# A change to a kernel

A Trainium2 kernel in raw Bass. Each change is traced through the code before it is run; then its result is given, and at the end why.

## The inputs

From the reference program:

~~~python
kernel_name = 'mk_adj_seq_d1_adj_512_18ca49'
_drawn_inputs = setup_inputs
def setup_inputs(seed: int = 0):
    np.random.seed(seed)
    _w = jnp.asarray
    def _rec_inputs():
        import jax
        import jax.numpy as jnp
        _gk = jax.random.key(seed)
        x = -0.0005207 + 1.001 * jax.random.normal(jax.random.fold_in(_gk, 1), (8192, 512), jnp.float32)
        _a = jax.random.bernoulli(jax.random.fold_in(_gk, 2), 0.00195312, (8192, 8192))
        adj = _a.astype(jnp.int32)
        return x, adj
    x, adj = _rec_inputs()
    def _L0_gnn_setup():
        import jax, jax.numpy as jnp
        import numpy as np
        N, DIM = (4096, 512)
        F_OUT = DIM // 8
        HID = int(DIM * 2.0)
        ALPHA = 0.2
        MASK_VAL = -9000000000000000.0
        def _layernorm(x, g, b, eps=1e-05):
            mu = x.mean(-1, keepdims=True)
            var = ((x - mu) ** 2).mean(-1, keepdims=True)
            return (x - mu) * jax.lax.rsqrt(var + eps) * g + b
        key = jax.random.key(seed)
        ks = jax.random.split(key, 8)
        x = jax.random.normal(ks[0], (N, DIM), jnp.float32)
        adj = jax.random.randint(ks[1], (N, N), 0, 2, jnp.int32)
        W = jax.random.normal(ks[2], (DIM, F_OUT), jnp.float32) * 0.1
        a = jax.random.normal(ks[3], (2 * F_OUT, 1), jnp.float32) * 0.1
        fc_w = jax.random.normal(ks[4], (DIM, F_OUT), jnp.float32) * 0.1
        fc_b = jnp.zeros((DIM,), jnp.float32)
        ln1_g = jnp.ones((DIM,), jnp.float32)
        ln1_b = jnp.zeros((DIM,), jnp.float32)
        ln2_g = jnp.ones((DIM,), jnp.float32)
        ln2_b = jnp.zeros((DIM,), jnp.float32)
        fc1_w = jax.random.normal(ks[5], (HID, DIM), jnp.float32) * 0.05
        fc1_b = jnp.zeros((HID,), jnp.float32)
        fc2_w = jax.random.normal(ks[6], (DIM, HID), jnp.float32) * 0.05
        fc2_b = jnp.zeros((DIM,), jnp.float32)
        return dict(x=x, adj=adj, W=W, a=a, fc_w=fc_w, fc_b=fc_b, ln1_g=ln1_g, ln1_b=ln1_b, ln2_g=ln2_g, ln2_b=ln2_b, fc1_w=fc1_w, fc1_b=fc1_b, fc2_w=fc2_w, fc2_b=fc2_b)
    _L0_gnn_all = _L0_gnn_setup()
    _L0_gnn_in = {k: v for k, v in _L0_gnn_all.items() if k in ('W', 'a', 'fc_w', 'fc_b', 'ln1_g', 'ln1_b', 'ln2_g', 'ln2_b', 'fc1_w', 'fc1_b', 'fc2_w', 'fc2_b', )}
    del _L0_gnn_all
    return {
        "x": x,
        "adj": adj,
        "L0_gnn_W": _L0_gnn_in["W"],
        "L0_gnn_a": _L0_gnn_in["a"],
        "L0_gnn_fc_w": _L0_gnn_in["fc_w"],
        "L0_gnn_fc_b": _L0_gnn_in["fc_b"],
        "L0_gnn_ln1_g": _L0_gnn_in["ln1_g"],
        "L0_gnn_ln1_b": _L0_gnn_in["ln1_b"],
        "L0_gnn_ln2_g": _L0_gnn_in["ln2_g"],
        "L0_gnn_ln2_b": _L0_gnn_in["ln2_b"],
        "L0_gnn_fc1_w": _L0_gnn_in["fc1_w"],
        "L0_gnn_fc1_b": _L0_gnn_in["fc1_b"],
        "L0_gnn_fc2_w": _L0_gnn_in["fc2_w"],
        "L0_gnn_fc2_b": _L0_gnn_in["fc2_b"],
    }
def setup_inputs(seed=0):
    import zlib
    import numpy as np
    out = dict(_drawn_inputs(seed))
    spreads = {'L0_gnn_fc_b': (0.0, 0.1),
     'L0_gnn_ln1_g': (1.0, 0.2),
     'L0_gnn_ln1_b': (0.0, 0.1),
     'L0_gnn_ln2_g': (1.0, 0.2),
     'L0_gnn_ln2_b': (0.0, 0.1),
     'L0_gnn_fc1_b': (0.0, 0.1),
     'L0_gnn_fc2_b': (0.0, 0.1)}
    factors = {}
    for name, (base, spread) in spreads.items():
        noise = np.random.default_rng([zlib.crc32(name.encode()), seed]).standard_normal(out[name].shape)
        drawn = base * np.exp(spread * noise) if base else spread * noise
        out[name] = jnp.asarray(drawn.astype(out[name].dtype))
    for name, factor in factors.items():
        out[name] = (out[name] * factor).astype(out[name].dtype)
    return out
~~~

## The kernel

This version passes the check below. Parts that the changes do not touch are left out, as marked.

~~~python
from contextlib import ExitStack
import concourse.bass as bass
from concourse import mybir
F32 = mybir.dt.float32
F32R = mybir.dt.float32r
BF16 = mybir.dt.bfloat16
I32 = mybir.dt.int32
I8 = mybir.dt.int8
U8 = mybir.dt.uint8
U32 = mybir.dt.uint32
FP8 = mybir.dt.float8e4
ALU = mybir.AluOpType
ACT = mybir.ActivationFunctionType
AX_X = mybir.AxisListType.X
RMAX = bass.bass_isa.ReduceOp.max
P = 128
Q = 32
SLOPE = 0.2
EPS = 1e-5
HEADROOM = 48.0
EDGE_BYTE = 0x40
EDGE_WORD = 0x40404040
class Steps:
    def __init__(self, eng, sem, before):
        self.eng, self.sem, self.n = eng, sem, before
    def did(self, ins):
        ins.then_inc(self.sem, 1)
        self.n = self.n + 1
    def wait(self):
        self.eng.wait_ge(self.sem, self.n)
def in_register(eng, value):
    return value if isinstance(value, int) else eng.snap(value)
def gat_layer(nc, x, adj, W, a, fc_wT, fc_b, ln1_g, ln1_b, ln2_g, ln2_b, fc1_wT, fc1_b, fc2_wT, fc2_b, out):
    N, D = x.shape
    F = W.shape[1]
    HID = fc1_wT.shape[1]
    KC = D // P
    HC = HID // P
    C1 = F + 1
    PART = 3 * C1
    NB = N // 512
    SUB = 4
    NBL = 16
    STG = 4
    QC = N // 4
    NT = N // P
    RING = 2
    BYTES = 2
    CR = 4
    def w_chunks(j):
        return range(j, j + 1) if j < 12 else range(2 * j - 12, min(2 * j - 10, 16))
    def act_chunks(n, b):
        return range(3 if isinstance(n, int) and n == 0 else 1 if b in (3, 4, 5) else 2, 4)
    EV = 14
    assert D == 512 and F == 64 and HID == 1024 and N == 8192
    s_dram = nc.dram_tensor("f_src_rows", [1, N], F32).ap()
    with ExitStack() as ctx:
        def sb(name, shape, dt):
            return ctx.enter_context(nc.sbuf_tensor(name, shape, dt))
        def sem(name):
            return ctx.enter_context(nc.semaphore(name))
        uv = sb("uv", [P, NT, 2 * PART], BF16)
        w1h = sb("w1h", [P, KC, HID], F32R)
        w1l = sb("w1l", [P, KC, HID], F32R)
        w2h = sb("w2h", [P, HC, D], F32R)
        w2l = sb("w2l", [P, HC, D], F32R)
# ... lines 67 to 72 left out
        xrows = sb("xrows", [P, SUB, D], F32)
        work = sb("work", [P, 2080], F32)
        xnext = sb("xnext", [P, 2, D], F32)
# ... lines 76 to 82 left out
        hT = sb("hT", [P, SUB * P], F32R)
        biases = sb("biases", [P, 2, D], F32)
        ident = sb("ident", [P, P], F32)
        ones = sb("ones", [P, P], F32)
# ... lines 87 to 93 left out
        b1c = sb("b1c", [P, HC], F32)
        lnc = sb("lnc", [P, 4, KC], F32)
        stat = sb("stat", [P, 4, 6], F32)
        mv = sb("mv", [P, 2, 4, 2], F32)
# ... lines 98 to 106 left out
        acc = ctx.enter_context(nc.psum_tensor("acc", [P, SUB, 512], F32))
        rowp = ctx.enter_context(nc.psum_tensor("rowp", [P, 2, 512], F32))
        turn = ctx.enter_context(nc.psum_tensor("turn", [P, 2, 512], F32))
        whs = edges[:, :, :].bitcast(F32).rearrange("p a b -> p (a b)").rearrange("p (t f) -> p t f", f=F)
        xin = [
            adj_ring[:, 0, :].bitcast(F32), adj_ring[:, 1, :].bitcast(F32),
            xrows[:, :, :].rearrange("p a b -> p (a b)"), work[:, 0:2048],
        ]
        xT = signs[:, :, :].bitcast(F32)
# ... lines 116 to 135 left out
        const_landed = sem("const_landed")
        late_landed = sem("late_landed")
        const_made = sem("const_made")
        prep_step = sem("prep_step")
# ... lines 140 to 163 left out
        fc_high = sem("fc_high")
        x_biased = sem("x_biased")
        out_biased = sem("out_biased")
        piece_landed = [sem(f"piece_landed{i}") for i in range(RING)]
        bytes_ready = sem("bytes_ready")
# ... lines 169 to 178 left out
        fc_done = sem("fc_done")
        x1_done = sem("x1_done")
        bn_done = sem("bn_done")
        aggr_done = sem("aggr_done")
        xhat2_ready = sem("xhat2_ready")
        var2_step = sem("var2_step")
        rstd2_ready = sem("rstd2_ready")
        h2_turned = sem("h2_turned")
        h2h_ready = sem("h2h_ready")
        h2l_ready = sem("h2l_ready")
        fc1_done = sem("fc1_done")
        gelu_done = sem("gelu_done")
        m_ready = sem("m_ready")
        fc2_done = sem("fc2_done")
        out_added = sem("out_added")
        stored = [sem(f"stored{i}") for i in range(2)]
        x_landed = sem("x_landed")
        w_landed = [sem(f"w_landed{i}") for i in range(4)]
        w_scaled = sem("w_scaled")
        w_high = sem("w_high")
        w_low = sem("w_low")
        c1_done = sem("c1_done")
        c1_ready = sem("c1_ready")
        CONSTS = 16 * 6
        block = ctx.enter_context(nc.Block())
        @block.sync
        def _(sp):
            def load_xin(b, u, quarters=(0, 1)):
                for q in quarters:
                    sp.dma_start(xin[u][Q * q:Q * q + Q, :],
                                 x[bass.ds(QC * q + P * b, P), :].rearrange("(p k) d -> p (k d)", k=4))\
                      .then_inc(xin_landed[u], 16)
            load_xin(0, 0)
            sp.dma_start(wraw, W.rearrange("(c p) f -> p c f", p=P)).then_inc(const_landed, 16)
            sp.dma_start(a_bc, a.to_broadcast([P, 2 * F])).then_inc(const_landed, 16)
            for i, v in enumerate((ln1_g, ln1_b, ln2_g, ln2_b)):
                sp.dma_start(lnc[:, i, :], v).then_inc(const_landed, 16)
            for u in range(1, 4):
                load_xin(u, u)
            sp.dma_start(b1c[:], fc1_b).then_inc(late_landed, 16)
            for i, v in enumerate((fc_b, fc2_b)):
                sp.dma_start(biases[:, i, :], v.to_broadcast([P, D])).then_inc(late_landed, 16)
            for h in range(2):
                sp.dma_start(fcs[F * h:F * h + F, :], fc_wT).then_inc(late_landed, 16)
            with sp.Fori(1, 4) as i:
                for u in range(4):
                    used = in_register(sp, 16 * i + (4 * u - 12))
# ... lines 226 to 233 left out
            def load_srows(n):
                sp.dma_start(srows[:, n % 2, :], s_dram[0:1, bass.ds(n * 512, 512)].to_broadcast([P, 512]))\
                  .then_inc(srow_landed, 16)
            load_srows(0)
            def load_piece(n, i):
                for q in (0, 1):
                    col = QC * q + 512 * (i // SUB)
                    sp.dma_start(adj_ring[Q * q:Q * q + Q, i % RING, :].rearrange("r (g c) -> r g c", g=4),
                                 adj[bass.ds(n * 512 + (i % SUB) * P, P), col:col + 512]
                                 .rearrange("(g r) c -> r g c", r=Q)).then_inc(piece_landed[i % RING], 16)
            def load_w(j):
                src = fc1_wT[P * (j // 2):P * (j // 2) + P, 512 * (j % 2):512 * (j % 2) + 512] if j < 8 \
                    else fc2_wT[P * (j - 8):P * (j - 8) + P, :]
                sp.dma_start(xrows[:, j % 4, :], src).then_inc(w_landed[j % 4], 16)
            for i in range(8):
                if i >= RING:
# ... lines 250 to 254 left out
            def load_x(m, p):
                sp.dma_start(xnext[:, :, :],
                             x[bass.ds(m * 512 + p * 256, 256), :].rearrange("(t p) d -> p t d", p=P))\
                  .then_inc(x_landed, 16)
            def store(m, p):
                sp.dma_start(out[bass.ds(m * 512 + p * 256, 256), :].rearrange("(t p) d -> p t d", p=P),
                             xrows[:, 2 * p:2 * p + 2, :]).then_inc(stored[p], 16)
            def ahead(n, j, last=False):
                if not (last and j >= 8):
                    due = in_register(sp, 16 * n + (j + 9 - RING))
                    sp.wait_ge(bytes_ready, due)
                    load_piece(n + (j + 8) // 16, (j + 8) % 16)
                if j == 4 and not last:
                    made = in_register(sp, 32 * n + 2)
                    sp.wait_ge(mask_step, made)
                    load_srows(n + 1)
            for j in range(16):
                ahead(0, j)
                for c in w_chunks(j - 1) if j else ():
                    if c < 12:
                        sp.wait_ge(w_low, c + 1)
                        load_w(c + 4)
            load_x(0, 0)
            def iteration(n, first=False, last=False):
                for j in range(16):
                    ahead(n, j, last)
                    if j == 2 and not first:
                        due = in_register(sp, 2 * n - 3)
                        sp.wait_ge(out_added, due)
                        store(n - 2, 0)
                    if j == 6:
                        due = in_register(sp, 4 * n - 2)
                        sp.wait_ge(x1_done, due)
                        load_x(n - 1, 1)
                    if j == 10 and not first:
                        due = in_register(sp, 2 * n - 2)
                        sp.wait_ge(out_added, due)
                        store(n - 2, 1)
                    if j == 13:
                        due = in_register(sp, 4 * n)
                        sp.wait_ge(x1_done, due)
                        load_x(n, 0)
            iteration(1, first=True)
            with sp.Fori(2, NB - 1) as n:
                iteration(n)
            iteration(NB - 1, last=True)
            sp.wait_ge(out_added, 2 * NB - 3)
            store(NB - 2, 0)
            sp.wait_ge(x1_done, 4 * NB - 2)
            load_x(NB - 1, 1)
            for p in range(2):
                if p:
                    sp.wait_ge(out_added, 2 * NB - 1)
                    store(NB - 1, 0)
                sp.wait_ge(out_added, 2 * NB - 2 + 2 * p)
                store(NB - 2 + p, 1)
            for p in range(2):
                sp.wait_ge(stored[p], 16 * NB)
        @block.gpsimd
        def _(pool):
# ... lines 315 to 320 left out
                               pattern=[[-1, P]], channel_multiplier=1).then_inc(const_made, 1)
            def inverse_of(b, s, used):
                pool.wait_ge(stats_done, b + 1)
                if used:
                    pool.wait_ge(xhat_act, 2 * b - 2)
                pool.tensor_tensor(rstd[:, s, :], mv[:, s, :, 1], eps[:], ALU.add)
                pool.tensor_tensor(shift[:, s, :], mv[:, s, :, 0], minus[:], ALU.mult).then_inc(var_step, 1)
                pool.wait_ge(var_step, 2 * b + 1)
                pool.tensor_tensor(rstd[:, s, :], rstd[:, s, :], mhalf[:], ALU.pow).then_inc(var_step, 1)
                pool.wait_ge(var_step, 2 * b + 2)
                pool.tensor_tensor(shift[:, s, :], shift[:, s, :], rstd[:, s, :], ALU.mult).then_inc(rstd_ready, 1)
            for b in range(2):
                inverse_of(b, b, False)
            with pool.Fori(1, NBL // 2) as i:
                for s in range(2):
                    inverse_of(2 * i + s, s, True)
            pool.wait_ge(table_step, 1)
            pool.partition_all_reduce(dmax[:, 1:2], dmax[:, 0:1], P, RMAX).then_inc(dmax_ready, 1)
            def scale_w(j):
                pool.wait_ge(c1_done, j + 1)
                pool.tensor_tensor(xrows[:, j % 4, :], xrows[:, j % 4, :],
                                   lnc[:, 2, j // 2:j // 2 + 1].to_broadcast([P, D]), ALU.mult).then_inc(w_scaled, 1)
            scale_w(0)
            for j in range(16):
                if j < 7:
                    scale_w(j + 1)
                pool.wait_ge(w_high, j + 1)
                hi, lo = (w1h, w1l) if j < 8 else (w2h, w2l)
                c, cols = (j // 2, slice(512 * (j % 2), 512 * (j % 2) + 512)) if j < 8 else (j - 8, slice(0, D))
                pool.tensor_tensor(lo[:, c, cols], xrows[:, j % 4, :], hi[:, c, cols].bitcast(F32), ALU.subtract)\
                    .then_inc(w_low, 1)
            def bias_x(m, p):
                pool.wait_ge(x_landed, 32 * m + (16 * p + 16))
                pool.tensor_tensor(xnext[:], xnext[:], biases[:, 0:1, :].to_broadcast([P, 2, D]), ALU.add)\
                    .then_inc(x_biased, 1)
            def layer_norm(m, p):
                for t in range(2):
                    h = 2 * p + t
                    pool.wait_ge(aggr_done, 4 * m + (h + 1))
                    pool.tensor_tensor(rstd2[:, t:t + 1], mv2[:, t, 1:2], eps[:, 0:1], ALU.add).then_inc(var2_step, 1)
                    pool.wait_ge(var2_step, 4 * m + (h + 1))
                    pool.tensor_tensor(rstd2[:, t:t + 1], rstd2[:, t:t + 1], mhalf[:, 0:1], ALU.pow)\
                        .then_inc(rstd2_ready, 1)
                pool.wait_ge(xhat2_ready, 4 * m + (2 * p + 2))
                xr = xrows[:, 2 * p:2 * p + 2, :]
                pool.tensor_tensor(xr, xr, biases[:, 1:2, :].to_broadcast([P, 2, D]), ALU.add).then_inc(out_biased, 1)
            pool.wait_ge(late_landed, 16 * 5)
            bias_x(0, 0)
            with pool.Fori(0, NB - 1) as m:
                layer_norm(m, 0)
                bias_x(m, 1)
                layer_norm(m, 1)
                bias_x(m + 1, 0)
            layer_norm(NB - 1, 0)
            bias_x(NB - 1, 1)
            layer_norm(NB - 1, 1)
        @block.scalar
        def _(act):
            def load_xin(b, u):
                for q in (2, 3):
                    act.dma_start(xin[u][Q * q:Q * q + Q, :],
                                  x[bass.ds(QC * q + P * b, P), :].rearrange("(p k) d -> p (k d)", k=4))\
                       .then_inc(xin_landed[u], 16)
            def load_piece(n, i):
                for q in (2, 3):
                    col = QC * q + 512 * (i // SUB)
                    act.dma_start(adj_ring[Q * q:Q * q + Q, i % RING, :].rearrange("r (g c) -> r g c", g=4),
                                  adj[bass.ds(n * 512 + (i % SUB) * P, P), col:col + 512]
                                  .rearrange("(g r) c -> r g c", r=Q)).then_inc(piece_landed[i % RING], 16)
            for u in range(4):
                load_xin(u, u)
            act.wait_ge(const_made, 1)
            act.activation(c1[:, 0:4], mhalf[:], ACT.Exp).then_inc(exp_table, 1)
            def move_xT(b, k):
                act.wait_ge(x_turned, 4 * b + (k + 1))
                act.activation(xT[:, k, :], turn[:, k % 2, :], ACT.Copy).then_inc(xT_ready, 1)
            def piece(b, u, first=False, more=True):
                act.wait_ge(rstd_ready, b + 1)
                for k in (2, 3):
                    xt = xin[u][:, D * k:D * k + D]
                    act.activation(xt, xt, ACT.Identity, scale=rstd[:, u % 2, k:k + 1], bias=shift[:, u % 2, k:k + 1])\
                       .then_inc(xhat_act, 1)
                if first:
                    act.wait_ge(prep_sums, 1)
                for k in range(4):
                    move_xT(b, k)
                if more:
                    load_xin(b + 4, u)
            for u in range(4):
                piece(u, u, first=(u == 0))
            with act.Fori(1, 3) as i:
                for u in range(4):
                    piece(4 * i + u, u)
# ... lines 414 to 418 left out
            act.activation(u_tab[:, :, 0], d_tab[:], ACT.Exp, bias=dmax[:, 2:3])
            act.activation(u_tab[:, :, 1], d_tab[:], ACT.Exp, scale=SLOPE, bias=dmax[:, 3:4]).then_inc(exps_done, 1)
            def parts(st):
                for t in range(2):
                    for v in range(2):
                        act.wait_ge(uv_rest, 6 * st + 2 * t + v + 1)
                        c = PART * v + C1 * t
                        act.activation(uv[:, 16 * st:16 * st + 16, c:c + C1], uf[v], ACT.Copy).then_inc(uv_part, 1)
            def load_next(n, i, last=False):
                if not (last and i + RING >= 16):
                    done = in_register(act, 16 * n + (i + 1))
                    act.wait_ge(bytes_ready, done)
                    load_piece(n + (i + RING) // 16, (i + RING) % 16)
            def to_bytes(n, i):
                slot, at = i % RING, i % BYTES
                act.wait_ge(piece_landed[slot], 64 * (8 * n + (i // RING + 1)))
                if not (isinstance(n, int) and n * 16 + i < BYTES):
                    act.wait_ge(turned, 16 * n + (i + 1 - BYTES))
                act.activation(byte_ring[:, at, :].bitcast(I8), adj_ring[:, slot, :], ACT.Sign, scale=-1.0, bias=0.5)\
                   .then_inc(bytes_ready, 1)
            def take_signs(n, b):
                if b == 0:
                    act.wait_ge(srow_landed, 16 * n + 16)
                if not (isinstance(n, int) and 16 * n + b < CR):
                    act.wait_ge(masks_used, 16 * n + (b + 1 - CR))
                    act.sem_inc(signs_begun, 1)
                for k in act_chunks(n, b):
                    last = act.activation(sbi[:, b % CR, :, k], srows[:, n % 2, :], ACT.Sign,
                                          bias=d_tab[:, 4 * b + k:4 * b + k + 1])
                last.then_inc(act_signs, 1)
# ... lines 449 to 452 left out
            parts(2)
            load_next(0, 0)
            load_next(0, 1)
            to_bytes(0, 2)
            to_bytes(0, 3)
            take_signs(0, 0)
            load_next(0, 2)
            load_next(0, 3)
            take_signs(0, 1)
            act.wait_ge(table_step, 8)
            act.activation(ab_tab[:], ab_tab[:], ACT.Exp).then_inc(exps_done, 1)
            take_signs(0, 2)
            act.activation(rstd[:, 0, :], mhalf[:], ACT.Gelu)
            to_bytes(0, 4)
            to_bytes(0, 5)
            parts(3)
            load_next(0, 4)
            def split_high(j):
                if j < 8:
                    act.wait_ge(w_scaled, j + 1)
                    high = w1h[:, j // 2, 512 * (j % 2):512 * (j % 2) + 512]
                else:
                    act.wait_ge(w_landed[j % 4], 16 * (j // 4 + 1))
                    high = w2h[:, j - 8, :]
                act.activation(high, xrows[:, j % 4, :], ACT.Copy).then_inc(w_high, 1)
            def move_hT(m, of=turn[:, 1, :]):
                act.wait_ge(h_turned, m + 1)
                act.activation(hT[:], of, ACT.Copy).then_inc(hT_ready, 1)
            def move_h2(m, p, t, of=turn[:, 1, :]):
                act.wait_ge(h2_turned, 4 * m + (2 * p + t + 1))
                act.activation(h2h[:, p, :, P * t:P * t + P], of.rearrange("p (c i) -> p c i", c=KC), ACT.Copy)\
                   .then_inc(h2h_ready, 1)
            def gelu(m, p, h, of=turn[:, 0, :]):
                act.wait_ge(fc1_done, 16 * m + (8 * p + h + 1))
                act.activation(m_f[:, h % 2, :], of[:, 0:256], ACT.Gelu, bias=c1[:, h:h + 1])
                act.activation(m_h[:, h % 2, :], of[:, 0:256], ACT.Gelu, bias=c1[:, h:h + 1])\
                   .then_inc(gelu_done, 1)
            def gelu_of_slot(n, j, halves):
                if j < 8 and halves > 1:
                    gelu(n - 2, 1, j)
                if j >= 8 and halves > 0:
                    gelu(n - 1, 0, j - 8)
            def chain(m, j):
                if j == 4:
                    move_hT(m)
                if j in (7, 8):
                    move_h2(m, 0, j - 7)
                if j in (14, 15):
                    move_h2(m, 1, j - 14)
            def slot(n, j, halves=2, last=False):
                if j >= 1:
                    gelu_of_slot(n, j - 1, halves)
                if halves:
                    chain(n - 1, j)
                if not (last and j >= 13):
                    take_signs(n + (j + 3) // 16, (j + 3) % 16)
                if not (last and j >= 11):
                    load_next(n + (j + 5) // 16, (j + 5) % 16, last)
                if not (last and j >= 10):
                    to_bytes(n + (j + 6) // 16, (j + 6) % 16)
                if j == 15:
                    gelu_of_slot(n, 15, halves)
            for j in range(16):
                slot(0, j, halves=0)
                for c in w_chunks(j):
                    split_high(c)
            act.wait_ge(c1_ready, 1)
            for j in range(16):
                slot(1, j, halves=1)
            with act.Fori(2, NB - 1) as n:
                for j in range(16):
                    slot(n, j)
            for j in range(16):
                slot(NB - 1, j, last=True)
            m = NB - 1
            for j in range(8):
                if j == 3:
# ... lines 530 to 540 left out
        def _(pe):
# ... lines 542 to 546 left out
            def project_x(b, u, k):
                pe.wait_ge(xT_ready, 4 * b + (k + 1))
                for c in range(KC):
                    mm = pe.matmul(rowp[:, u % 2, 66 * k:66 * k + 66], xT[:, k, P * c:P * c + P], wx[:, c, :],
                                   start=(k == 0 and c == 0), stop=(c == KC - 1), skip_group_check=True)
                if k == 3:
                    mm.then_inc(wh_done, 1)
            def piece(b, u, before):
                for k in range(4):
                    if k < 2:
                        pe.wait_ge(xhat_done, 2 * b + (k + 1))
                    else:
                        pe.wait_ge(xhat_act, 2 * b + (k - 1))
                    for c in range(KC):
# ... lines 561 to 570 left out
            for u in range(1, 4):
                piece(u, u, True)
            with pe.Fori(1, 4) as i:
                for u in range(4):
                    piece(4 * i + u, u, True)
# ... lines 576 to 599 left out
            def turn_h(m, to=turn[:, 1, :]):
                pe.wait_ge(evac_step, EV * m + EV)
                if not (isinstance(m, int) and m == 0):
                    pe.wait_ge(h2l_ready, 4 * m)
                for s in range(SUB):
                    mm = pe.transpose(to[:, P * s:P * s + P], hcat[:, s, :].bitcast(F32), ident[:])
                mm.then_inc(h_turned, 1)
            def fc(m, p, t, to=turn[:, 1, :]):
                if p == 0 and t == 0:
                    pe.wait_ge(hT_ready, m + 1)
                if p == 1 and t == 0:
                    pe.wait_ge(h2l_ready, 4 * m + 2)
                if t:
                    pe.wait_ge(x1_done, 4 * m + (2 * p + 1))
                rows = hT[:, P * (2 * p + t):P * (2 * p + t) + P]
                pe.matmul(to, rows, fch[:], start=True, stop=False)
                pe.matmul(to, rows, fcl[:], start=False, stop=True).then_inc(fc_done, 1)
            def turn_h2(m, p, t, to=turn[:, 1, :]):
                pe.wait_ge(xhat2_ready, 4 * m + (2 * p + t + 1))
                if t == 0:
                    pe.wait_ge(x1_done, 4 * m + (2 * p + 2))
                else:
                    pe.wait_ge(h2l_ready, 4 * m + (2 * p + 1))
                for c in range(KC):
                    mm = pe.transpose(to[:, P * c:P * c + P], xhat[:, t, P * c:P * c + P], ident[:])
                mm.then_inc(h2_turned, 1)
            def fc1(m, p, h, to=turn[:, 0, :], free=0):
                if h == 0:
                    pe.wait_ge(h2l_ready, 4 * m + (2 * p + 2))
                if not (isinstance(m, int) and m == 0 and p == 0 and h == 0):
                    pe.wait_ge(gelu_done, 16 * m + (8 * p + h - free))
                for c in range(KC):
                    w, wl = w1h[:, c, P * h:P * h + P], w1l[:, c, P * h:P * h + P]
                    pe.matmul(to[:, 0:256], w, h2h[:, p, c, :], start=(c == 0), stop=False)
                    pe.matmul(to[:, 0:256], w, h2l[:, p, c, :], start=False, stop=False)
                    mm = pe.matmul(to[:, 0:256], wl, h2h[:, p, c, :], start=False, stop=(c == KC - 1))
                mm.then_inc(fc1_done, 1)
            def fc2(m, p, h):
                pe.wait_ge(m_ready, 16 * m + (8 * p + h + 1))
                if h == 0 and not (isinstance(m, int) and m == 0 and p == 0):
                    pe.wait_ge(out_added, 2 * m + p)
                for t in range(2):
                    hi, lo = m_h[:, h % 2, P * t:P * t + P], m_l[:, h % 2, P * t:P * t + P]
                    pe.matmul(rowp[:, t, :], hi, w2h[:, h, :], start=(h == 0), stop=False)
                    pe.matmul(rowp[:, t, :], hi, w2l[:, h, :], start=False, stop=False)
                    mm = pe.matmul(rowp[:, t, :], lo, w2h[:, h, :], start=False, stop=(h == HC - 1))
                if h == HC - 1:
                    mm.then_inc(fc2_done, 1)
            def chain(m, j):
                if j == 3:
                    turn_h(m)
                if j in (4, 5):
                    fc(m, 0, j - 4)
                if j in (6, 7):
                    turn_h2(m, 0, j - 6)
                if j in (11, 12):
                    fc(m, 1, j - 11)
                if j in (13, 14):
                    turn_h2(m, 1, j - 13)
            def slot(n, j, halves=2):
                if j:
                    attend(n, j)
                if halves:
                    chain(n - 1, j)
                if j < 8 and halves > 1:
                    fc1(n - 2, 1, j)
                if j >= 8:
                    fc1(n - 1, 0, j - 8)
                if j == 0 and halves > 1:
                    fc2(n - 2, 0, 7)
                if 1 <= j < 9 and halves > 1:
                    fc2(n - 2, 1, j - 1)
                if j >= 9:
                    fc2(n - 1, 0, j - 9)
                if j == 0:
                    attend(n, j)
            def fc1_bias(j):
                pe.wait_ge(w_landed[j % 4], 16 * (j // 4 + 1))
                for i in range(4):
                    h = 4 * (j % 2) + i
                    mm = pe.matmul(rowp[:, 0, h:h + 1], xrows[:, j % 4, P * i:P * i + P], lnc[:, 3, j // 2:j // 2 + 1],
                                   start=(j == 0 and i == 0), stop=(j >= 6), skip_group_check=True)
                mm.then_inc(c1_done, 1)
            for b in range(16):
                if 1 <= b <= 8:
                    fc1_bias(b - 1)
                attend(0, b)
            pe.wait_ge(c1_ready, 1)
            pe.wait_ge(w_low, 16)
            for j in range(16):
                slot(1, j, halves=1)
# ... lines 691 to 724 left out
        def _(dve):
            def stats(b, i, u):
                dve.wait_ge(xin_landed[u], 64 * i + 64)
                for k in range(4):
                    last = dve.bn_stats(stat[:, k, :], xin[u][:, D * k:D * k + D])
                last.then_inc(stats_step, 1)
                dve.wait_ge(stats_step, b + 1)
                dve.sem_inc(aggr_begun, 1)
                for k in range(4):
                    last = dve.bn_aggr(mv[:, u % 2, k, :], stat[:, k, :])
                last.then_inc(stats_done, 1)
                dve.wait_ge(stats_done, b + 1)
# ... lines 737 to 754 left out
            def normalise(b, u):
                dve.wait_ge(rstd_ready, b + 1)
                for k in range(2):
                    xt = xin[u][:, D * k:D * k + D]
                    dve.tensor_scalar(xt, xt, mv[:, u % 2, k, 0:1], rstd[:, u % 2, k:k + 1], ALU.subtract, ALU.mult)\
                       .then_inc(xhat_done, 1)
            def keep_wh(b, u):
                dve.wait_ge(wh_done, b + 1)
                got = rowp[:, u % 2, 0:264].rearrange("p (k f) -> p k f", k=4)
                dve.tensor_tensor(whs[:, bass.ds(4 * b, 4), :], got[:, :, 0:F],
                                  crow[:, 0:F].unsqueeze(1).to_broadcast([P, 4, F]), ALU.add)
                dve.tensor_scalar(s_tab[:, bass.ds(4 * b, 4)], got[:, :, F], crow[:, F:F + 1], None, ALU.add)
                dve.tensor_scalar(d_tab[:, bass.ds(4 * b, 4)], got[:, :, F + 1], crow[:, F + 1:F + 2], None,
                                  ALU.add).then_inc(wh_ready, 1)
            def split_fc():
                dve.wait_ge(late_landed, 16 * 5)
                dve.tensor_copy(fch[:], fcs).then_inc(fc_high, 1)
                dve.wait_ge(fc_high, 1)
                dve.tensor_tensor(fcl[:], fcs, fch[:].bitcast(F32), ALU.subtract)
            for u in range(4):
# ... lines 775 to 779 left out
                if u:
                    keep_wh(u - 1, u - 1)
            with dve.Fori(1, 3) as i:
                for u in range(4):
                    b = 4 * i + u
# ... lines 785 to 796 left out
            tab.did(dve.tensor_reduce(dmax[:, 0:1], d_tab[:], AX_X, ALU.max))
            tab.did(dve.tensor_scalar(nd_tab[:], d_tab[:], -1.0, None, ALU.mult))
            dve.wait_ge(dmax_ready, 1)
            tab.did(dve.tensor_scalar(dmax[:, 2:3], dmax[:, 1:2], -1.0, HEADROOM, ALU.mult, ALU.add))
            tab.did(dve.tensor_scalar(dmax[:, 3:4], dmax[:, 1:2], -SLOPE, HEADROOM, ALU.mult, ALU.add))
            def uv_rows(st):
                for t in range(3):
                    for v in range(2):
                        us = u_tab[:, 16 * st:16 * st + 16, v:v + 1]
                        if t == 0:
                            dve.tensor_copy(uf[v][:, :, F:C1], us)
                            dve.tensor_tensor(uf[v][:, :, 0:F], whs[:, 16 * st:16 * st + 16, :],
                                              us.to_broadcast([P, 16, F]), ALU.mult).then_inc(uv_rest, 1)
                        else:
                            c = PART * v + C1 * (t - 1)
                            dve.wait_ge(uv_part, 4 * st + 2 * t + v - 1)
                            rest = uf[v] if t == 1 else uv[:, 16 * st:16 * st + 16, c + C1:c + 2 * C1]
                            dve.tensor_tensor(rest, uf[v], uv[:, 16 * st:16 * st + 16, c:c + C1], ALU.subtract)\
                               .then_inc(uv_rest, 1)
                dve.wait_ge(uv_rest, 6 * st + 6)
            def row_tables():
                dve.wait_ge(s_turned, 1)
                tab.did(dve.tensor_scalar(t_tab, turn[:, 0, 0:NT], dmax[:, 1:2], None, ALU.add))
                tab.wait()
                tab.did(dve.scalar_tensor_tensor(lt_tab, t_tab, SLOPE, t_tab, ALU.mult, ALU.max))
                tab.wait()
                tab.did(dve.tensor_tensor(ab_tab[:, :, 0], t_tab, lt_tab, ALU.subtract))
                tab.did(dve.scalar_tensor_tensor(ab_tab[:, :, 1], t_tab, SLOPE, lt_tab, ALU.mult, ALU.subtract))
                tab.did(dve.tensor_reduce(wsum[:], turn[:, 1, :].rearrange("p (t f) -> p f t", f=F), AX_X, ALU.add))
            def turn_piece(n, i):
                st = i // SUB
                dve.wait_ge(bytes_ready, 16 * n + (i + 1))
                if i % SUB == 0 and not (isinstance(n, int) and 16 * n + 4 * st < 8):
                    dve.wait_ge(masks_used, 16 * n + (4 * st - 4))
                g = 4 * (i % SUB)
                dst = edges[:, st % 2, :].rearrange("p (b g r) -> p g b r", b=4, r=Q)[:, g:g + 4, :, :]
                dve.transpose(dst, byte_ring[:, i % BYTES, :].bitcast(U32).rearrange("p (g b w) -> p g b w", g=4, b=4))\
                   .then_inc(turned, 1)
            def own_signs(n, b):
                if not (isinstance(n, int) and 16 * n + b < CR):
                    dve.wait_ge(masks_used, 16 * n + (b + 1 - CR))
                if b == 0:
                    dve.wait_ge(srow_landed, 16 * n + 16)
                for k in range(act_chunks(n, b).start):
                    last = dve.tensor_scalar(sbu[:, b % CR, :, k], srows[:, n % 2, :], nd_tab[:, 4 * b + k:4 * b + k + 1],
                                             float(EDGE_BYTE), ALU.is_lt, ALU.mult)
                last.then_inc(dve_signs, 1)
            def masks(n, b):
# ... lines 845 to 855 left out
            def sum_parts(m):
                ev = Steps(dve, evac_step, EV * m)
                dve.wait_ge(masks_used, 16 * m + 16)
                for s in range(SUB):
                    ev.did(dve.tensor_reduce(red[:, s, :, :], accp[:, s, :, :, :], AX_X, ALU.add))
            def attention_rows(m, half):
                ev = Steps(dve, evac_step, EV * m + (SUB + 5 * half))
                none, total, inverse = den[:, 0, :], den[:, 1, :], den[:, 2, :]
                if half:
                    ev.wait()
                    ev.did(dve.tensor_tensor(hp, none.unsqueeze(2).to_broadcast([P, SUB, F]),
                                             wsum[:].unsqueeze(1).to_broadcast([P, SUB, F]), ALU.mult))
                    ev.wait()
                    ev.did(dve.tensor_tensor(num[:, :, 0:F], num[:, :, 0:F], hp, ALU.add))
                    ev.wait()
                    ev.did(dve.tensor_tensor(hp, num[:, :, 0:F], inverse.unsqueeze(2).to_broadcast([P, SUB, F]),
                                             ALU.mult))
                    ev.wait()
                    ev.did(dve.tensor_copy(hcat[:, :, 0:F], hp))
                    ev.wait()
                    ev.did(dve.tensor_tensor(hcat[:, :, F:2 * F], hp, hcat[:, :, 0:F].bitcast(F32), ALU.subtract))
                    return
                ev.wait()
                ab = ab_tab[:, bass.ds(4 * m, 4), :].unsqueeze(3).to_broadcast([P, SUB, 2, C1])
                ev.did(dve.tensor_tensor(red, red, ab, ALU.mult))
                ev.wait()
                ev.did(dve.tensor_tensor(num, red[:, :, 0, :], red[:, :, 1, :], ALU.add))
                ev.wait()
                ev.did(dve.tensor_scalar(none, num[:, :, F], 0.0, None, ALU.is_equal))
                ev.wait()
                ev.did(dve.scalar_tensor_tensor(total, none, float(N), num[:, :, F], ALU.mult, ALU.add))
                ev.wait()
                ev.did(dve.reciprocal(inverse, total))
            def add_out(m, p):
                dve.wait_ge(out_biased, 2 * m + (p + 1))
                dve.wait_ge(fc2_done, 2 * m + (p + 1))
                xr = xrows[:, 2 * p:2 * p + 2, :]
                dve.tensor_tensor(xr, rowp[:, :, :], xr, ALU.add).then_inc(out_added, 1)
            def add_attention(m, p, t, of=turn[:, 1, :]):
                at = 4 * m + (2 * p + t + 1)
                if t == 0:
                    dve.wait_ge(x_biased, 2 * m + (p + 1))
                    if not (isinstance(m, int) and m == 0):
                        dve.wait_ge(stored[p], 16 * m)
                        dve.sem_inc(aggr_begun, 1)
                dve.wait_ge(fc_done, at)
                xr = xrows[:, 2 * p + t, :]
                dve.tensor_tensor(xr, of, xnext[:, t, :], ALU.add).then_inc(x1_done, 1)
                dve.wait_ge(x1_done, at)
                dve.bn_stats(stat[:, t, :], xr).then_inc(bn_done, 1)
                dve.wait_ge(bn_done, at)
                dve.sem_inc(aggr_begun, 1)
                dve.bn_aggr(mv2[:, t, :], stat[:, t, :]).then_inc(aggr_done, 1)
            def normalise2(m, p, t):
                dve.wait_ge(rstd2_ready, 4 * m + (2 * p + t + 1))
                dve.tensor_scalar(xhat[:, t, :], xrows[:, 2 * p + t, :], mv2[:, t, 0:1], rstd2[:, t:t + 1],
                                  ALU.subtract, ALU.mult).then_inc(xhat2_ready, 1)
            def low_h2(m, p, t, of=turn[:, 1, :]):
                dve.wait_ge(h2h_ready, 4 * m + (2 * p + t + 1))
                dve.tensor_tensor(h2l[:, p, :, P * t:P * t + P], of.rearrange("p (c i) -> p c i", c=KC),
                                  h2h[:, p, :, P * t:P * t + P].bitcast(F32), ALU.subtract).then_inc(h2l_ready, 1)
            def low_m(m, p, h):
                dve.wait_ge(gelu_done, 16 * m + (8 * p + h + 1))
                dve.tensor_tensor(m_l[:, h % 2, :], m_f[:, h % 2, :], m_h[:, h % 2, :].bitcast(F32), ALU.subtract)\
                   .then_inc(m_ready, 1)
            def slot(n, j, halves=2, last=False):
                m = n - 1
                def turns(*ahead):
                    for i in ahead:
                        if not (last and j + i >= 16):
                            turn_piece(n + (j + i) // 16, (j + i) % 16)
                def low_m_of(j):
                    if j < 8 and halves > 1:
                        low_m(n - 2, 1, j)
                    if j >= 8 and halves > 0:
                        low_m(n - 1, 0, j - 8)
                if j == 0 and halves > 1:
                    low_m(n - 2, 0, 7)
                if j == 1 and halves > 1:
                    add_out(n - 2, 0)
                if j == 9 and halves > 1:
                    add_out(n - 2, 1)
                if not (last and j >= 13):
                    own_signs(n + (j + 3) // 16, (j + 3) % 16)
                if halves:
                    if j in (7, 8):
                        low_h2(m, 0, j - 7)
                    if j in (14, 15):
                        low_h2(m, 1, j - 14)
                if j:
                    low_m_of(j - 1)
                if halves:
                    if j in (5, 6):
                        add_attention(m, 0, j - 5)
                    if j in (12, 13):
                        add_attention(m, 1, j - 12)
                if j % 4 == 0:
                    turns(4, 5)
                if j % 4 in (1, 2):
                    turns(5)
                if not (last and j >= 14):
                    masks(n + (j + 2) // 16, (j + 2) % 16)
                if halves:
                    if j < 2:
                        attention_rows(m, j)
                    if j in (5, 6):
                        normalise2(m, 0, j - 5)
                    if j in (12, 13):
                        normalise2(m, 1, j - 12)
                if j == 15:
                    sum_parts(n)
            dve.wait_ge(exps_done, 1)
            uv_rows(0)
            uv_rows(1)
            dve.wait_ge(wsum_done, 1)
            turn_piece(0, 0)
            turn_piece(0, 1)
            uv_rows(2)
            turn_piece(0, 2)
            turn_piece(0, 3)
            own_signs(0, 0)
            masks(0, 0)
            row_tables()
            own_signs(0, 1)
            masks(0, 1)
            own_signs(0, 2)
            uv_rows(3)
            for j in range(16):
                slot(0, j, halves=0)
                if j == 9:
                    dve.wait_ge(c1_done, 8)
                    dve.tensor_tensor(c1[:], rowp[:, 0, 0:HC], b1c[:], ALU.add).then_inc(c1_ready, 1)
            dve.wait_ge(exps_done, 2)
            for j in range(16):
                slot(1, j, halves=1)
            with dve.Fori(2, NB - 1) as n:
                for j in range(16):
                    slot(n, j)
            for j in range(16):
                slot(NB - 1, j, last=True)
            m = NB - 1
            low_m(m - 1, 0, 7)
            attention_rows(m, 0)
            attention_rows(m, 1)
            add_out(m - 1, 0)
            for j in range(8):
                if j in (5, 6):
                    add_attention(m, 0, j - 5, of=acc[:, (j - 1) % 2, :])
                    normalise2(m, 0, j - 5)
                if j == 7:
                    low_h2(m, 0, 0, of=acc[:, 2, :])
                low_m(m - 1, 1, j)
            low_h2(m, 0, 1, of=acc[:, 3, :])
            for j in range(8):
                if j == 1:
                    add_out(m - 1, 1)
                if j in (4, 5):
                    add_attention(m, 1, j - 4, of=acc[:, (j - 1) % 2, :])
                    normalise2(m, 1, j - 4)
                if j in (6, 7):
                    low_h2(m, 1, j - 6, of=acc[:, 2 + (j - 1) % 2, :])
                low_m(m, 0, j)
            for j in range(8):
                if j == 1:
                    add_out(m, 0)
                low_m(m, 1, j)
            add_out(m, 1)
_INS = ["x", "adj", "W", "a", "fc_wT", "fc_b", "ln1_g", "ln1_b", "ln2_g", "ln2_b", "fc1_wT", "fc1_b", "fc2_wT", "fc2_b"]
def kernel(x, adj, L0_gnn_W, L0_gnn_a, L0_gnn_fc_w, L0_gnn_fc_b, L0_gnn_ln1_g, L0_gnn_ln1_b, L0_gnn_ln2_g,
           L0_gnn_ln2_b, L0_gnn_fc1_w, L0_gnn_fc1_b, L0_gnn_fc2_w, L0_gnn_fc2_b):
    import numpy as np
    import concourse.bacc as bacc
    from concourse import mybir
    from concourse.bass_utils import run_bass_kernel_spmd
    def columns(v):
        return np.asarray(v).reshape(-1, 128).T
    given = dict(
        x=x, adj=adj, W=L0_gnn_W, a=np.asarray(L0_gnn_a).reshape(1, -1),
        fc_wT=np.asarray(L0_gnn_fc_w).T, fc_b=np.asarray(L0_gnn_fc_b).reshape(1, -1),
        ln1_g=columns(L0_gnn_ln1_g), ln1_b=columns(L0_gnn_ln1_b),
        ln2_g=columns(L0_gnn_ln2_g), ln2_b=columns(L0_gnn_ln2_b),
        fc1_wT=np.asarray(L0_gnn_fc1_w).T, fc1_b=columns(L0_gnn_fc1_b),
        fc2_wT=np.asarray(L0_gnn_fc2_w).T, fc2_b=np.asarray(L0_gnn_fc2_b).reshape(1, -1),
    )
    nc = bacc.Bacc("TRN2", target_bir_lowering=False, num_devices=1, dynamic_dma_scratch_size=1024)
    arrays, args = {}, []
    for name in _INS:
        v = np.ascontiguousarray(given[name])
        arrays[f"in_{name}"] = v
        args.append(nc.dram_tensor(f"in_{name}", v.shape, mybir.dt.from_np(v.dtype), kind="ExternalInput").ap())
    args.append(nc.dram_tensor("out_rows", arrays["in_x"].shape, mybir.dt.float32, kind="ExternalOutput").ap())
# ... lines 1047 to 1050 left out
~~~

## The check

Each version is built for the chip and then run in the instruction-level simulator with its race detector on. The run must end, and the outputs must be finite and agree with the reference within bounds. A version can fail by a data race, a semaphore race, a deadlock, NaN or inf, wrong values, a read of memory that it has not written, or a refusal by the build. The simulator fills memory that was never written with NaN and refuses most reads of bytes that still belong to an earlier tile. The race detector takes semaphore waits and drains, with what follows from them, as order. Queue order serves between TensorE's matmuls and transposes, except in the row-tile case below; on another engine it does not order a compute instruction's write after an earlier compute instruction's read, whatever the distance. It also counts as data races, when nothing orders them, two engines on one PSUM bank and 32-partition quadrant, reads included; two matmuls from different row tiles of one tiling mode into one bank and quadrant; and two Pool instructions in which different Q7 cores both read or both write the same 16 partitions, the cores being counted from each operand's start partition. A wait on an engine's compute instruction covers its earlier compute instructions. Most reads of SBUF or PSUM bytes last written under another tensor's name are refused, padding included.

## Change 1, to the kernel above

~~~diff
--- before.py
+++ after.py
@@ -194,7 +194,6 @@
         stored = [sem(f"stored{i}") for i in range(2)]
         x_landed = sem("x_landed")
         w_landed = [sem(f"w_landed{i}") for i in range(4)]
-        w_scaled = sem("w_scaled")
         w_high = sem("w_high")
         w_low = sem("w_low")
         c1_done = sem("c1_done")
@@ -336,23 +335,6 @@
                     inverse_of(2 * i + s, s, True)
             pool.wait_ge(table_step, 1)
             pool.partition_all_reduce(dmax[:, 1:2], dmax[:, 0:1], P, RMAX).then_inc(dmax_ready, 1)
-            def scale_w(j):
-                pool.wait_ge(c1_done, j + 1)
-                pool.tensor_tensor(xrows[:, j % 4, :], xrows[:, j % 4, :],
-                                   lnc[:, 2, j // 2:j // 2 + 1].to_broadcast([P, D]), ALU.mult).then_inc(w_scaled, 1)
-            scale_w(0)
-            for j in range(16):
-                if j < 7:
-                    scale_w(j + 1)
-                pool.wait_ge(w_high, j + 1)
-                hi, lo = (w1h, w1l) if j < 8 else (w2h, w2l)
-                c, cols = (j // 2, slice(512 * (j % 2), 512 * (j % 2) + 512)) if j < 8 else (j - 8, slice(0, D))
-                pool.tensor_tensor(lo[:, c, cols], xrows[:, j % 4, :], hi[:, c, cols].bitcast(F32), ALU.subtract)\
-                    .then_inc(w_low, 1)
-            def bias_x(m, p):
-                pool.wait_ge(x_landed, 32 * m + (16 * p + 16))
-                pool.tensor_tensor(xnext[:], xnext[:], biases[:, 0:1, :].to_broadcast([P, 2, D]), ALU.add)\
-                    .then_inc(x_biased, 1)
             def layer_norm(m, p):
                 for t in range(2):
                     h = 2 * p + t
@@ -361,19 +343,9 @@
                     pool.wait_ge(var2_step, 4 * m + (h + 1))
                     pool.tensor_tensor(rstd2[:, t:t + 1], rstd2[:, t:t + 1], mhalf[:, 0:1], ALU.pow)\
                         .then_inc(rstd2_ready, 1)
-                pool.wait_ge(xhat2_ready, 4 * m + (2 * p + 2))
-                xr = xrows[:, 2 * p:2 * p + 2, :]
-                pool.tensor_tensor(xr, xr, biases[:, 1:2, :].to_broadcast([P, 2, D]), ALU.add).then_inc(out_biased, 1)
-            pool.wait_ge(late_landed, 16 * 5)
-            bias_x(0, 0)
-            with pool.Fori(0, NB - 1) as m:
+            with pool.Fori(0, NB) as m:
                 layer_norm(m, 0)
-                bias_x(m, 1)
                 layer_norm(m, 1)
-                bias_x(m + 1, 0)
-            layer_norm(NB - 1, 0)
-            bias_x(NB - 1, 1)
-            layer_norm(NB - 1, 1)
         @block.scalar
         def _(act):
             def load_xin(b, u):
@@ -468,13 +440,12 @@
             parts(3)
             load_next(0, 4)
             def split_high(j):
+                act.wait_ge(w_landed[j % 4], 16 * (j // 4 + 1))
                 if j < 8:
-                    act.wait_ge(w_scaled, j + 1)
-                    high = w1h[:, j // 2, 512 * (j % 2):512 * (j % 2) + 512]
+                    act.activation(w1h[:, j // 2, 512 * (j % 2):512 * (j % 2) + 512], xrows[:, j % 4, :], ACT.Copy,
+                                   scale=lnc[:, 2, j // 2:j // 2 + 1]).then_inc(w_high, 1)
                 else:
-                    act.wait_ge(w_landed[j % 4], 16 * (j // 4 + 1))
-                    high = w2h[:, j - 8, :]
-                act.activation(high, xrows[:, j % 4, :], ACT.Copy).then_inc(w_high, 1)
+                    act.activation(w2h[:, j - 8, :], xrows[:, j % 4, :], ACT.Copy).then_inc(w_high, 1)
             def move_hT(m, of=turn[:, 1, :]):
                 act.wait_ge(h_turned, m + 1)
                 act.activation(hT[:], of, ACT.Copy).then_inc(hT_ready, 1)
@@ -886,6 +857,25 @@
                 ev.did(dve.scalar_tensor_tensor(total, none, float(N), num[:, :, F], ALU.mult, ALU.add))
                 ev.wait()
                 ev.did(dve.reciprocal(inverse, total))
+            def split_low(j):
+                dve.wait_ge(w_high, j + 1)
+                raw = xrows[:, j % 4, :]
+                if j < 8:
+                    cols = slice(512 * (j % 2), 512 * (j % 2) + 512)
+                    dve.scalar_tensor_tensor(w1l[:, j // 2, cols], raw, lnc[:, 2, j // 2:j // 2 + 1],
+                                             w1h[:, j // 2, cols].bitcast(F32), ALU.mult, ALU.subtract)\
+                       .then_inc(w_low, 1)
+                else:
+                    dve.tensor_tensor(w2l[:, j - 8, :], raw, w2h[:, j - 8, :].bitcast(F32), ALU.subtract)\
+                       .then_inc(w_low, 1)
+            def bias_x(m, p):
+                dve.wait_ge(x_landed, 32 * m + (16 * p + 16))
+                dve.tensor_tensor(xnext[:], xnext[:], biases[:, 0:1, :].to_broadcast([P, 2, D]), ALU.add)\
+                   .then_inc(x_biased, 1)
+            def bias_out(m, p):
+                dve.wait_ge(xhat2_ready, 4 * m + (2 * p + 2))
+                xr = xrows[:, 2 * p:2 * p + 2, :]
+                dve.tensor_tensor(xr, xr, biases[:, 1:2, :].to_broadcast([P, 2, D]), ALU.add).then_inc(out_biased, 1)
             def add_out(m, p):
                 dve.wait_ge(out_biased, 2 * m + (p + 1))
                 dve.wait_ge(fc2_done, 2 * m + (p + 1))
@@ -962,6 +952,14 @@
                         normalise2(m, 0, j - 5)
                     if j in (12, 13):
                         normalise2(m, 1, j - 12)
+                    if j == 3:
+                        bias_x(m, 0)
+                    if j == 10:
+                        bias_x(m, 1)
+                    if j == 11:
+                        bias_out(m, 0)
+                if j == 2 and halves > 1:
+                    bias_out(m - 1, 1)
                 if j == 15:
                     sum_parts(n)
             dve.wait_ge(exps_done, 1)
@@ -982,6 +980,8 @@
             uv_rows(3)
             for j in range(16):
                 slot(0, j, halves=0)
+                for c in w_chunks(j):
+                    split_low(c)
                 if j == 9:
                     dve.wait_ge(c1_done, 8)
                     dve.tensor_tensor(c1[:], rowp[:, 0, 0:HC], b1c[:], ALU.add).then_inc(c1_ready, 1)
@@ -999,6 +999,10 @@
             attention_rows(m, 1)
             add_out(m - 1, 0)
             for j in range(8):
+                if j == 2:
+                    bias_out(m - 1, 1)
+                if j == 3:
+                    bias_x(m, 0)
                 if j in (5, 6):
                     add_attention(m, 0, j - 5, of=acc[:, (j - 1) % 2, :])
                     normalise2(m, 0, j - 5)
@@ -1009,6 +1013,9 @@
             for j in range(8):
                 if j == 1:
                     add_out(m - 1, 1)
+                    bias_out(m, 0)
+                if j == 2:
+                    bias_x(m, 1)
                 if j in (4, 5):
                     add_attention(m, 1, j - 4, of=acc[:, (j - 1) % 2, :])
                     normalise2(m, 1, j - 4)
@@ -1018,6 +1025,7 @@
             for j in range(8):
                 if j == 1:
                     add_out(m, 0)
+                    bias_out(m, 1)
                 low_m(m, 1, j)
             add_out(m, 1)
 _INS = ["x", "adj", "W", "a", "fc_wT", "fc_b", "ln1_g", "ln1_b", "ln2_g", "ln2_b", "fc1_wT", "fc1_b", "fc2_wT", "fc2_b"]
~~~

### Trace

1. The hunks in order:
   - The `w_scaled` semaphore goes.
   - Pool loses `scale_w`, the `w_low` subtract loop, `bias_x`, the `out_biased` add, and the waits on `c1_done`, `w_high`, `x_landed`, `xhat2_ready` and `late_landed`. Its loop becomes `Fori(0, NB)`.
   - ACT `split_high(j)` now waits on `w_landed` and scales by `lnc[:, 2, ...]` while it writes `w1h`.
   - DVE gains `split_low`, `bias_x` and `bias_out`.
   - DVE `slot` calls `bias_out(m-1,1)` at j=2, `bias_x` at j=3 and 10, and `bias_out(m,0)` at j=11.
   - The n=0 loop calls `split_low(c)`, and the tail loops get the matching bias calls.

2. Operands of the new `split_high`. Scale is a [128,1] fp32 column, a form that ACTIVATE takes as a pointer operand. `Copy` with a pointer scale appears nowhere else in the printed code, where pointer scales go with `Identity`. The Trainium skill page on ScalarE gives scale as an immediate or a per-partition pointer, and names no exclusion for Copy, though Copy has its own operand handling in the back end. A small builder risk stays open.

3. Operands of `split_low`. It computes raw * lnc - w1h, both tensors in SBUF and starting at partition 0, with one [P,1] scalar. `scalar_tensor_tensor` is a VectorE form already used. Arithmetic for j<8: high = rounded raw*g, low = raw*g - high. This equals the former split. For j>=8 it is raw - w2h as before. Values hold.

4. Is `lnc` landed for ACT? Column 2 comes under `const_landed`. The lines that wait on it are not printed. ACT waits `rstd_ready`, `xT_ready`'s producers, `exps_done`'s predecessors and `w_landed` long after, and PE already reads `lnc[:, 3]`. The deciding wait is left out, so nothing rests on it.

5. Waits that went with `scale_w`. Formerly `pool.wait_ge(c1_done, j + 1)` stood before the scale, and `w_scaled` -> `w_high` -> `w_low` followed. So `w_low >= c+1` implied, for c<8, that PE's `fc1_bias(c)` had finished reading `xrows[:, c % 4, :]`. SP uses just that: `sp.wait_ge(w_low, c + 1)` and then `load_w(c + 4)`, which writes slot `(c+4) % 4 = c % 4`. Now `w_low` implies only `w_high` and `w_landed`. Does some other path still order `fc1_bias(c)` before `load_w(c+4)`?

6. Trip c=0. PE runs attend(0,0), then `fc1_bias(0)` (b=1), then attend(0,1). SP reaches `load_w(4)` in its iteration j=1, having passed `ahead(0,1)`, which waits `bytes_ready >= 8`, and `w_low >= 1`. `bytes_ready` 8 is `to_bytes(0,7)`, in ACT slot 1. Before it in that slot, `take_signs(0,4)` waits `masks_used >= 1`. The printed uses (`16*m+16` for a whole block, `b+1-CR` for a ring of 4) give one increment per attend, so 1 means attend(0,0). That precedes `fc1_bias(0)` in PE order and does not cover it.

7. The DVE side of c=0. `split_low(0)` is at the end of slot 0. `own_signs(0,3)` needs no `masks_used`, since 3 < CR. `turn_piece(0,4)` and `(0,5)` have st=1, and 4 < 8, so no wait on PE. `to_bytes(0,7)` needs `turned >= 6`, met by piece 5. The body of `masks` is left out; to cover the read, masks(0,2) or an earlier one would have to wait on attend(0,1), while the sign ring is four deep.

8. Middle trip, c=3. SP issues `load_w(7)` into slot 3 at j=4, after `bytes_ready >= 11`, that is `to_bytes(0,10)` in ACT slot 4. `take_signs(0,7)` there waits `masks_used >= 4`, attend(0,3), which covers `fc1_bias(2)`. `turn_piece(0,8)` in DVE slot 4 waits `masks_used >= 4` too. `fc1_bias(3)` comes after attend(0,3) and before attend(0,4). Again one short. `mask_step >= 2` is waited for at j=4 only after the piece load and concerns early DVE masks.

9. Last such trip, c=7. `load_w(11)` goes out at SP j=8 after `w_low >= 8`. DVE's `c1_done >= 8` wait stands after `split_low(9)`, so it cannot cover it either. ACT slot 8 gives `masks_used >= 8`, attend(0,7), hence `fc1_bias(6)` only. The pair PE read of `xrows` slot c%4 against the DMA write of the same slot is unordered for every c from 0 to 7.

10. Could this show as a semaphore race instead? `load_w(4)` also raises `w_landed[0]` from 16 to 32 while PE may not have passed its wait for 16. The second DMA is ordered after the first through `w_low`, so the wait for 16 is met by the first one's increments. Monotone counters overtaking a waiter occur elsewhere, as `masks_used` against DVE. The memory conflict is the firmer finding.

11. Deadlock in the n=0 loop. `split_low(j)` needs `split_high(j)` in ACT slot j, behind `to_bytes(0,j+6)`, which needs `turned >= j+5`. DVE has turned piece j+4 by slot j before `split_low`. SP waits `w_low(j)` only at its iteration j, and piece j+6 was loaded at j-2. No cycle.

12. `bias_x(m,1)` at j=10 waits `x_landed >= 32m+32`. SP issues that load at j=6 after `x1_done >= 4m+2`, from DVE slot 6. `bias_x(m,0)` at j=3 uses the load issued at j=13 one block earlier, or for m=0 the one issued after SP's n=0 loop. In the tail both loads follow `x1_done` counts already reached. `x1_done` covers the reads of `xnext`.

13. `bias_out(m,0)` at j=11 precedes `add_out(m,0)` at j=1 two slots-of-block later, and `bias_out(n-2,1)` at j=2 precedes `add_out(n-2,1)` at j=9. The xhat reads of `xrows` are covered by `xhat2_ready`. Tail calls keep the counter order 2m+1, 2m+2.

14. Pool's lost `xhat2_ready` wait: it now overwrites `rstd2[:, 0]` for p=1 after `aggr_done >= 4m+3`. That aggregate follows `normalise2(m,0,0)` on DVE, and a wait covers earlier instructions. `mv2` is protected by DVE's `rstd2_ready` wait. Closed.

15. Weighing: the bias moves hold up and the `Copy` scale is a minor build risk. The lost `c1_done` edge leaves the weight reload of `xrows` free to run against PE's `fc1_bias` reads, first at c=0. An order-based detector should report this on any schedule. The forecast is a data race on `xrows`.

Verdict before the run: it fails with a data race (chance of passing: 10 in 100).

### Result

The version failed with a data race.

~~~text
RaceCondition: Single-core race (core 0)
WRITE(xrows) without proper synchronization with prior op READ(xrows) which is PE instruction #558, but this WRITE is only synchronized with PE instructions through #557. The current op is SDMA packets on HWDGE queue of SP (qSPDynamicHW) engines 0,1,2,3,4,5,6,7,8,9,10,11,12,13,14,15 (#73 on engine 0).
Prior Instruction I-2766 :  PE Matmult wait:S[w_landed0]>=16 out=[dt.float32@rowp_set:[[1024, 128], [1, 1]]] in=[dt.float32@lnc_set+12:[[16, 128], [1, 1]], dt.float32@xrows_set:[[2048, 128], [1, 128]]] start_tensor_calc=True stop_tensor_calc=False tile_size=(128, 128) tile_position=(0, 0) 
Current Instruction I-195 :  SP DMACopy wait:S[w_low]>=1 out=[dt.float32@xrows_set:[[2048, 128], [1, 512]]] in=[dt.float32@in_fc1_wT_set+262144:[[1024, 128], [1, 512]]] queue=qSPDynamicHW mode=Copy oob_is_err=True cce_op=AluOpType.bypass single_packet=False ant_dge_precooked=True  update:S[w_landed0]+=16
~~~

## Trying a fix

Steps 5 and 6 found this. PE #558 is `fc1_bias(0)`'s last matmul on `xrows` slot 0, and the writer is `load_w(4)`, holding only `w_low` >= 1. SP needs `c1_done` >= c + 1 for c below 8; waiting there leaves DVE unstalled.

~~~diff
--- before.py
+++ after.py
@@ -273,4 +273,6 @@
                     if c < 12:
                         sp.wait_ge(w_low, c + 1)
+                        if c < 8:
+                            sp.wait_ge(c1_done, c + 1)
                         load_w(c + 4)
             load_x(0, 0)
~~~

Each reload for c from 0 to 7 now follows the reads of `fc1_bias(c)`, and its increment of `w_landed` follows PE's wait. `fc1_bias(c)` needs only weights that SP issued earlier and attend(0,c), whose pieces are already requested, so no cycle appears. DVE's `c1_done` >= 8 wait covers DVE's later writes of `xrows`. The remaining risk is a hidden fault in the moved bias adds or the scaled `Copy`. Chance of passing: 85 in 100.

The patched version passed the check.

The run confirms that the `c1_done` wait ends the reported race and that no second fault shows; the patched version was not run on a chip. The patch cures the fault: it puts back the order that Pool's `c1_done` wait gave, and the moved work stays on ACT and DVE. Waiting in `split_low` should serve too (not run).

"last matmul" is false: #558 is the first, with `start_tensor_calc=True` and `xrows` offset 0. The cycle argument rests partly on the unprinted `attend`.

## Why change 1 failed

The rule comes from the check and the code: a DMA that refills a buffer needs waits or drains, with what follows from them, that cover every engine's last read of it, and a count covers only the instructions in the chain behind it. Before the change Pool's `scale_w` tied PE into that chain.

A chip is exposed too. The Trainium skill's overview says that engines run in parallel and meet only through semaphores. A late PE would form the fc1 bias from chunk 4's weights, with no error (not run).

The trace in hindsight. The forecast before the run was right. Step 5 decided it by following the lost `c1_done` wait to `load_w(c + 4)`, and step 6 placed SP's cover one attend short.

Step 13 is false in "two slots-of-block later": `bias_out(m, 0)` runs in block m+1 and `add_out(n - 2, 0)` in block m+2, one block later. Its conclusion stands. Step 11's "in ACT slot j" holds only for chunks 0 to 12: `w_chunks` puts chunk 13 in slot 12 and chunks 14 and 15 in slot 13, on ACT and DVE alike, so its conclusion stands as well.

Steps 6 to 9 lean in part on the unprinted `attend` and `masks`; the message confirms only c=0. Step 4 left the landing of `lnc` to unprinted lines. The patched version settles that doubt and step 2's doubt about `Copy` with a pointer scale, for build and simulator. Step 10 was right to put the semaphore second: the later increments of `w_landed` are ordered after the ones that PE's wait counted, which is enough to make them safe.

To carry over. When work moves to another engine and its waits are deleted, list what each deleted wait implied for later users of the signal it fed. Here a buffer refill trusted `w_low` to cover a second reader, PE, that only the deleted `c1_done` wait had tied in.
